# A change to a kernel

A Trainium2 kernel in raw Bass. Each change is traced through the code before it is run; then its result is given, and at the end why.

## The inputs

The reference program's inputs, by name, type and shape:

~~~text
x: float32 [4, 512, 512]
fside_BxSx1_0: float32 [4, 512, 1]
cond_2048: float32 [4, 512]
L1_cond_ada_w: float32 [512, 3072]
L1_cond_ada_b: float32 [3072]
L1_cond_qkv_w: float32 [512, 6144]
L1_cond_qkv_b: float32 [6144]
L1_cond_out_w: float32 [2048, 512]
L1_cond_out_b: float32 [512]
L1_cond_ffn_w1: float32 [512, 2048]
L1_cond_ffn_b1: float32 [2048]
L1_cond_ffn_w2: float32 [2048, 512]
L1_cond_ffn_b2: float32 [512]
~~~

## The kernel

This version passes the check below. Parts that the changes do not touch are left out, as marked.

~~~python
from contextlib import ExitStack
import numpy as np
import concourse.bass as bass
from concourse import mybir
F32 = mybir.dt.float32
F32R = mybir.dt.float32r
I32 = mybir.dt.int32
U16 = mybir.dt.uint16
BF16 = mybir.dt.bfloat16
F16 = mybir.dt.float16
ALU = mybir.AluOpType
ACT = mybir.ActivationFunctionType
AX = mybir.AxisListType
P = 128
B, T, D = 4, 512, 512
# ... lines 16 to 20 left out
C = D // P
NT = T // P
KC = F // P
HALF = 1024
# ... lines 25 to 34 left out
ROWS = (slice(0, T // 2), slice(T // 2, T))
# ... lines 36 to 40 left out
BANKS = {"out": (7, 4, 5, 6, 7), "mlp_out": (4, 5, 6, 7), "mlp_in": (4, 5, 6, 7, 0, 1, 2, 4, 5, 0, 1, 6, 7, 2, 0, 1)}
def mlp_in_users(bank, before=KC):
    return 1 + max((f for f in range(before) if BANKS["mlp_in"][f] == bank), default=-1)
# ... lines 44 to 71 left out
def places():
# ... lines 73 to 76 left out
    for h in range(H):
        place[qk_half(h)] = (1, h % 2)
# ... lines 79 to 84 left out
def qk_half(h):
    if h < 2:
        return 2 + h
    if h < 14:
        return 4 + 6 * ((h - 2) // 4) + 2 + (h - 2) % 4
    return 24 + h - 14
# ... lines 91 to 115 left out
def is_t0(t):
    return isinstance(t, int) and t == 0
def count_split(t):
    return FIRST_V if is_t0(t) else NCOUNT
def unit(step):
    return UNIT if step >= LEVEL else 1.0
def first_splits(h):
    halves = [qk_half(h + 2)] if h + 2 < H else [unit_half(1, h + 2 - H)]
# ... lines 124 to 132 left out
def block_kernel(nc, x, cond, weights, ada_w, cols, out):
    ctx = ExitStack()
    with ctx:
# ... lines 136 to 148 left out
        xm = new("xm", [P, NT, D], F32)
        adj = new("adj", [P, NT, D], F32)
        rank = adj[:, :, :].rearrange("p i d -> p (i d)")
        keys = rank.bitcast(I32)
        keys16 = rank.bitcast(U16).rearrange("p (n s) -> p n s", s=2)
        xT = new("xT", [P, 2, C, T], F32R)
# ... lines 155 to 159 left out
        adaw = at("adaw", [P, C, 6 * D], F32, act_at)
        prob_at = room(NT * T * 4)
        prob = at("prob", [P, NT, T], F32, prob_at)
        xr = at("xr", [P, NT, D], F32, prob_at)
        pt_at = room(2 * NT * T * 4)
        probT = at("probT", [P, 2, NT, T], F32R, pt_at)
        low = at("low", [P, NT * T], F32, pt_at)
        eqm = at("eqm", [P, NT * T], BF16, pt_at + NT * T * 4)
# ... lines 168 to 171 left out
        gate_row = at("gate_row", [P, 2, D], F32, v_at)
        z = at("z", [P, NT, D], F32, v_at + 8192)
        x2 = at("x2", [P, NT, D], F32, v_at + 16384)
# ... lines 175 to 188 left out
        before = new("before", [P, P], F16)
        ada = new("ada", [P, 6 * C, B], F32)
        ada1 = new("ada1", [P, 2 * C], F32)
# ... lines 192 to 216 left out
        need = new("need", [P, 1], F32)
# ... lines 218 to 228 left out
        gate_rows = nc.dram_tensor("gate_rows", (B * 2 * C, P), F32, kind="Internal").ap()
        by_rows = weights[unit_half(8, 0):unit_half(8, 0) + 8].rearrange("(u j) p n -> j p u n", j=2)
        bank = [ctx.enter_context(nc.psum_tensor(f"bank{i}", [P, 512], F32)) for i in range(8)]
# ... lines 232 to 243 left out
        q_done, k_done, v_done, pv_done = sem("q_done"), sem("k_done"), sem("v_done"), sem("pv_done")
# ... lines 245 to 251 left out
        zt_done, xt_full, xt_hi, xt_lo = sem("zt_done"), sem("xt_full"), sem("xt_hi"), sem("xt_lo")
        xt_lo0, xm_first = sem("xt_lo0"), sem("xm_first")
# ... lines 254 to 261 left out
        ties_counted, ranks_ready, xm_ready = sem("ties_counted"), sem("ranks_ready"), sem("xm_ready")
# ... lines 263 to 279 left out
        def desk(k):
# ... lines 281 to 284 left out
            return xT[:, :, :, :].rearrange("p a c t -> p (a c t)")[:, at:at + 2 * HALF]\
# ... lines 286 to 291 left out
        def w_wait(eng, b, n):
            if is_first(b) and n in PRE:
                eng.wait_ge(w_in[PLACE[n]], 16 * (w_credit(PLACE[n]) + before_in_place(n, PRE) + 1))
            elif is_first(b):
                eng.wait_ge(w_ready, AT[n] + 1)
            else:
                eng.wait_ge(w_in[PLACE[n]], b * (16 * USES[PLACE[n]]) + 16 * (TURN[n] + 1))
        @block.sync
        def _(sp):
# ... lines 301 to 333 left out
            def load_qk(b, h):
                if h >= 2:
                    load_split(b, qk_half(h), k_done, b * H + (h - 1))
                else:
                    load_split(b, qk_half(h), y2_tile, b * OUT_TILES)
            def load_unit_half(b, u, half):
# ... lines 340 to 342 left out
                elif u == 1:
                    load_split(b, n, k_done, b * H + (H - 1 + half))
# ... lines 345 to 355 left out
            def load_x(b):
                sp.dma_start(rank, seq(x_seq, b)).then_inc(xn_in, 16)
# ... lines 358 to 372 left out
            def load_gate_row(b):
                wait_apart(sp, y_added, b + 1)
                rows = gate_rows.rearrange("(b k) p -> b (k p)", b=B)
                sp.dma_start(gate_row[:, :, :].rearrange("p k d -> p (k d)"), rows[b:b + 1].to_broadcast([P, 2 * D]))\
# ... lines 377 to 386 left out
            def first_sequence():
# ... lines 388 to 390 left out
                wait_apart(sp, xm_ready, 1)
# ... lines 392 to 421 left out
            def sequence(b, last=False):
# ... lines 423 to 426 left out
                if not last:
                    wait_apart(sp, xm_ready, b + 1)
# ... lines 429 to 456 left out
            for i in range(NT):
                sp.dma_start(rank[:, i * T:(i + 1) * T], x_seq[0][:, i * T:(i + 1) * T]).then_inc(x0_in[i], 16)
# ... lines 459 to 471 left out
        def _(pool):
# ... lines 473 to 480 left out
            pool.drain()
# ... lines 482 to 485 left out
            nc.gpsimd.affine_select(out=before[:, :], in_=ones[:, :], compare_op=ALU.is_gt, fill=0.0,
# ... lines 487 to 493 left out
            def split_lo(k):
                region, half = PLACE[ORDER[k]]
                span = slice(half * HALF, (half + 1) * HALF)
                pool.wait_ge(w_hi, k + 1)
                nc.gpsimd.tensor_tensor(w[:, region, 1, span], wraw[:, k % 2, :],
                                        w[:, region, 0, span].bitcast(F32), ALU.subtract)\
# ... lines 500 to 506 left out
            def first_rows_lo(b):
                for c in range(C):
                    pool.wait_ge(xt_full, (b * LNS + 2) * C + (c + 1))
                    pool.wait_ge(xt_hi, (b * LNS + 2) * C + (c + 1))
                    nc.gpsimd.tensor_tensor(xT[:, 1, c, ROWS[0]], tmp[:, c, ROWS[0]],
                                            xT[:, 0, c, ROWS[0]].bitcast(F32), ALU.subtract).then_inc(xt_lo0, 1)
            def scale_low():
                nc.gpsimd.tensor_scalar(low[:, :], keys16[:, :, 0], UNIT, None, ALU.mult).then_inc(low_scaled, 1)
            def split_on_desk(k):
# ... lines 516 to 523 left out
                nc.gpsimd.tensor_tensor(desk(k)[:, 1, :], wraw[:, k % 2, :], desk(k)[:, 0, :].bitcast(F32),
                                        ALU.subtract).then_inc(w_ready, 1)
            def finish_modulation():
                ada_b = small[:, COLS["ada_b"][0]:COLS["ada_b"][1]]
                pool.wait_ge(ada_raw, 1)
                wait_apart(pool, xm_first, 1)
                nc.gpsimd.tensor_tensor(ada[:, :, :], ada[:, :, :],
                                        ada_b.unsqueeze(2).to_broadcast([P, 6 * C, B]), ALU.add)
                pool.drain()
                for part in (1, 4):
                    nc.gpsimd.tensor_scalar(ada[:, part * C:(part + 1) * C, :], ada[:, part * C:(part + 1) * C, :],
                                            1.0, None, ALU.add)
                pool.drain()
                nc.gpsimd.tensor_copy(ada1[:, :], ada[:, 0:2 * C, 0]).then_inc(ada_ready, 1)
# ... lines 538 to 583 left out
        def _(act_e):
# ... lines 585 to 589 left out
            def topk_count(t, step):
                at = count_split(t)
                src = keys16[:, at:, 1] if step < LEVEL else low[:, at:]
# ... lines 593 to 598 left out
            def topk_sides(t):
                act_e.wait_ge(cand_ready, t * (STEPS + 1) + STEPS + 1)
                with nc.allow_low_precision(reason=EXACT):
                    nc.scalar.activation(signs[:, :], low[:, :], ACT.Sign, bias=cand[:, :], scale=-1.0,
# ... lines 603 to 606 left out
                nc.scalar.activation(low[:, :], low[:, :], ACT.Identity, bias=far_cand[:, :], scale=FAR / unit(LEVEL))\
                    .then_inc(far_ready, 1)
            def ln_root(k, lo=0, hi=NT):
                act_e.wait_ge(var_ready, k + 1)
                nc.scalar.activation(std[:, lo:hi], meanvar[:, lo:hi, 1], ACT.Sqrt, bias=eps[:, :])\
                    .then_inc(std_ready, 1)
            def ln_hi(k, shift, scale1, rows=slice(0, T), root_at=None):
                for c in range(C):
                    if c == root_at:
                        ln_root(k + 1, NT // 2, NT)
                    act_e.wait_ge(zt_done, k * C + (c + 1))
                    nc.scalar.activation(xT[:, 0, c, rows], bank[c][:, rows], ACT.Identity,
                                         bias=shift[:, c:c + 1], scale=scale1[:, c:c + 1]).then_inc(xt_hi, 1)
                    nc.scalar.activation(tmp[:, c, rows], bank[c][:, rows], ACT.Identity,
                                         bias=shift[:, c:c + 1], scale=scale1[:, c:c + 1]).then_inc(xt_full, 1)
# ... lines 622 to 638 left out
            def split_qk(b, h):
                if h >= 2:
                    split_hi(b, qk_half(h), k_done, b * H + (h - 1))
                else:
                    split_hi(b, qk_half(h), y2_tile, b * OUT_TILES)
            def split_unit(b, u, *halves_of_it):
                for half in halves_of_it or (0, 1):
# ... lines 646 to 648 left out
                    elif u == 1:
                        split_hi(b, n, k_done, b * H + H)
# ... lines 651 to 668 left out
            def qk_part(b, h):
                act_e.wait_ge(q_done, b * H + (h + 1))
# ... lines 671 to 673 left out
                act_e.wait_ge(k_done, b * H + (h + 1))
# ... lines 675 to 714 left out
            def sequence(b, last=False):
# ... lines 716 to 741 left out
                ln_root(b * LNS + 2, 0, NT // 2)
                ln_hi(b * LNS + 2, ada2[:, C:2 * C], ada2[:, 2 * C:3 * C], ROWS[0], C - 1)
                split_unit(b, 5, 0)
                ln_hi(b * LNS + 3, ada2[:, C:2 * C], ada2[:, 2 * C:3 * C], ROWS[1])
# ... lines 746 to 763 left out
                for u in range(4):
                    for r in range(4):
# ... lines 766 to 769 left out
                        if 4 * u + r >= GELU_LAG:
                            next_count(("mlp_out", u, r))
                        if (u, r) == (0, 2):
                            split_unit(b, 10, 0)
                        elif (u, r) == (1, 2):
                            split_unit(b, 11, 0)
                        elif (u, r) == (2, 0):
                            split_unit(b, 11, 1)
                            if not last:
                                ln_root(b * LNS + LNS + 1)
                        elif not last and (u, r) in ((2, 3), (3, 1)):
                            split_v(b + 1, 0, u - 2)
                if not last:
                    ln_hi(b * LNS + LNS + 1, ada1[:, 0:C], ada1[:, C:2 * C])
            act_e.dma_start(small[:, :], cols).then_inc(small_in, 16)
            act_e.dma_start(tb[:, :], cond[0:1, :].to_broadcast([P, T])).then_inc(tb_in, 16)
            act_e.wait_ge(consts_ready, CONSTS)
            nc.scalar.activation(table[:, :], ident[:, 0:1], ACT.Exp)
            topk_exp(0)
            act_e.wait_ge(small_in, 16)
            for step in range(STEPS):
                topk_count(0, step)
            topk_sides(0)
            act_e.wait_ge(ada_done, 1)
            nc.scalar.copy(ada[:, :, :].rearrange("p m b -> p (m b)"), bank[0][:, 0:6 * C * B]).then_inc(ada_raw, 1)
            ln_root(0, 0, NT // 2)
            act_e.wait_ge(ada_ready, 1)
            act_e.wait_ge(gates_turned, 1)
            nc.scalar.copy(gate_t[:, :], bank[4][0:B * 2 * C, 0:P]).then_inc(gates_copied, 1)
            for i in range(DESKS):
                act_e.wait_ge(desk_saved[i], 16 * len(range(i, len(PRE), DESKS)))
            ln_hi(0, ada1[:, 0:C], ada1[:, C:2 * C], ROWS[0], C // 2)
            ln_hi(1, ada1[:, 0:C], ada1[:, C:2 * C], ROWS[1])
            sequence(0)
            for b in range(1, B - 1):
                sequence(b)
            sequence(B - 1, last=True)
        @block.vector
        def _(dve):
            V = nc.vector
            def count(t, step):
                end = count_split(t)
                src = keys16[:, :end, 1] if step < LEVEL else low[:, :end]
                with nc.allow_low_precision(reason=EXACT):
                    V.tensor_scalar(passed_v[:, :end], src, cand[:, :], None, op0=ALU.is_ge, op1=ALU.add,
                                    accum_out=cnt_v[:, :]).then_inc(counted_v, 1)
                if is_t0(t):
                    far = TOP_BIT / (1 << step % LEVEL) / 2 * unit(step)
                    V.tensor_scalar(bounds[:, 0:1], cand[:, :], -far, None, ALU.add)
                    V.tensor_scalar(bounds[:, 1:2], cand[:, :], far, None, ALU.add)
                    dve.drain()
            def start_level(t, step):
                V.memset(cand[:, :], (TOP_BIT - 0.5) * unit(step)).then_inc(cand_ready, 1)
                dve.drain()
                count(t, step)
            def topk_rowmax(t):
                if t:
                    dve.wait_ge(xn_in, t * 16)
                for i in range(NT):
                    if not t:
                        dve.wait_ge(x0_in[i], 16)
                    V.tensor_reduce(nxmax[:, i:i + 1], adj[:, i, :], AX.X, ALU.max, negate=True)\
                        .then_inc(xmax_ready, 1)
# ... lines 833 to 836 left out
            def topk_adj(t, lo, hi):
                dve.wait_ge(xexp_done, t * NT + hi)
                V.reciprocal(rinv[:, lo:hi], nxsum[:, lo:hi])
                dve.drain()
                for i in range(lo, hi):
                    V.tensor_scalar(factor[:, i:i + 1], rinv[:, i:i + 1], scur[:, i:i + 1], None, ALU.mult)
                dve.drain()
# ... lines 844 to 847 left out
                dve.drain()
            def topk_keys(t, lo, hi):
                for i in range(lo, hi):
                    dve.wait_ge(diag_done, t * NT + i + 1)
                    part = keys[:, i * T:(i + 1) * T]
                    V.tensor_scalar(flip, part, 31, -(1 << 31), ALU.arith_shift_right, ALU.bitwise_or)
                    dve.drain()
                    V.tensor_tensor(part, part, flip, ALU.bitwise_xor)
                    dve.drain()
            def topk_step(t, step):
                topk_move(t, step)
                if step % LEVEL != LEVEL - 1:
                    count(t, step + 1)
            def topk_move(t, step):
                dve.wait_ge(total_ready, t * STEPS + (step + 1))
                bit = TOP_BIT / (1 << step % LEVEL)
                if is_t0(t):
                    move = V.tensor_scalar(cand[:, :], total(step)[:, 0:1], bounds[:, 0:1], bounds[:, 1:2],
                                           ALU.max, ALU.min)
                else:
                    bit *= unit(step)
                    V.tensor_scalar(step_up[:, :], total(step)[:, 1:2], 0.5, float(KTOP - P * NCOUNT // 2) - 0.5,
                                    ALU.mult, ALU.add)
                    dve.drain()
                    V.tensor_scalar(step_up[:, :], total(step)[:, 0:1], step_up[:, :], bit, ALU.is_gt, ALU.mult)
                    dve.drain()
                    move = V.tensor_scalar(cand[:, :], cand[:, :], step_up[:, :], -bit / 2, ALU.add, ALU.add)
                if step != LEVEL - 1:
                    move.then_inc(cand_ready, 1)
                dve.drain()
                if step == LEVEL - 1:
                    if is_t0(t):
                        dve.wait_ge(low_scaled, 1)
                    V.scalar_tensor_tensor(low[:, :], keys16[:, :, 1], cand[:, :], low[:, :], ALU.subtract, ALU.add)
                    dve.drain()
                    start_level(t, step + 1)
                elif step == STEPS - 1:
                    with nc.allow_low_precision(reason=EXACT):
# ... lines 886 to 905 stand in the diff
            def row_stats(src, part, lo, hi, tiles=range(NT)):
                for i in tiles:
                    V.bn_stats(stats[:, i, part, :], src[:, i, lo:hi])
            def normalise(k, src, parts, lo=0, hi=NT):
                take_moments(lo, hi, parts)
                scale_rows(k, src, lo, hi)
            def take_moments(lo, hi, parts):
                dve.drain()
                for i in range(lo, hi):
                    ins = V.bn_aggr(meanvar[:, i, :], stats[:, i, 0:parts, :].rearrange("p a s -> p (a s)"))
                ins.then_inc(var_ready, 1)
                dve.drain()
                for i in range(lo, hi):
                    V.tensor_scalar(var[:, i:i + 1], meanvar[:, i, 1:2], EPS, None, ALU.add)
                dve.drain()
            def scale_rows(k, src, lo, hi):
                dve.wait_ge(std_ready, k + 1)
                V.reciprocal(rstd[:, lo:hi], std[:, lo:hi])
                dve.drain()
                V.tensor_tensor(newt[:, lo:hi], rstd[:, lo:hi], rstd[:, lo:hi], ALU.mult)
                dve.drain()
                V.scalar_tensor_tensor(newt[:, lo:hi], newt[:, lo:hi], -0.5, var[:, lo:hi], ALU.mult, ALU.mult)
                dve.drain()
                V.scalar_tensor_tensor(rstd[:, lo:hi], newt[:, lo:hi], 1.5, rstd[:, lo:hi], ALU.add, ALU.mult)
                dve.drain()
                for i in range(lo, hi):
                    V.tensor_scalar(z[:, i, :], src[:, i, :], meanvar[:, i, 0:1], rstd[:, i:i + 1],
                                    ALU.subtract, ALU.mult).then_inc(z_ready, 1)
            def modulate_lo(k, rows=slice(0, T), done=xt_lo):
                for c in range(C):
                    dve.wait_ge(xt_full, k * C + (c + 1))
                    dve.wait_ge(xt_hi, k * C + (c + 1))
                    V.tensor_tensor(xT[:, 1, c, rows], tmp[:, c, rows], xT[:, 0, c, rows].bitcast(F32),
                                    ALU.subtract).then_inc(done, 1)
            def v_part(b, idx):
                dve.wait_ge(v_hi, b * H + (idx + 1))
                bk = bank[4 + idx] if idx < 4 else bank[7]
                V.scalar_tensor_tensor(v[:, (idx // 4) % 2, 1, idx % 4, :], bk[:, :], V_DOWN,
                                       v[:, (idx // 4) % 2, 0, idx % 4, :].bitcast(F32), ALU.mult, ALU.subtract)\
                    .then_inc(v_lo, 1)
            def biased_lo(dst, src, bias, hi):
                return V.scalar_tensor_tensor(dst, src, bias, hi.bitcast(F32), ALU.add, ALU.subtract)
# ... lines 948 to 968 left out
            def head(b, h, last):
                k = b * H + h
                for i in range(NT):
                    dve.wait_ge(scores, b * (H * NT) + (h * NT + i + 1))
                    V.reduce_max(rowmax[:, i:i + 1], bank[i][:, :], AX.X)
                    dve.drain()
# ... lines 975 to 981 left out
                for pair in range(PAIRS):
                    two = slice(2 * pair, 2 * pair + 2)
# ... lines 984 to 986 left out
                    dve.drain()
                    V.reciprocal(rinv[:, two], rowsum[:, two]).then_inc(rinv_ready, 1)
                dve.drain()
                for i in range(NT):
                    dve.wait_ge(p16_hi, k * NT + i + 1)
                    V.scalar_tensor_tensor(halves_of(h)[:, i, 1, :], prob[:, i, :], rinv[:, i:i + 1],
                                           halves_of(h)[:, i, 0, :], ALU.mult, ALU.subtract).then_inc(p16_lo, 1)
                if h + 1 < H:
                    qk_part(b, h + 1)
                dve.drain()
# ... lines 997 to 1005 left out
            def gate(gated, u, bias, gates, bk, rows=slice(0, T)):
                V.tensor_scalar(yT[:, u, rows], bk[:, rows], col(bias, u), gates[:, u:u + 1],
                                ALU.add, ALU.mult).then_inc(gated, 1)
            def hidden_lo(b, f):
                dve.wait_ge(h_hi, b * KC + (f + 1))
                V.tensor_tensor(act[:, 1, f, :], tmp[:, f % 4, :], act[:, 0, f, :].bitcast(F32),
                                ALU.subtract).then_inc(h_lo, 1)
            def sequence(b, last=False):
# ... lines 1014 to 1025 left out
                def attn_gate(u, half=0):
                    dve.wait_ge(y_done, b * Y_PIECES + (u + 1 + half))
                    gate(y_gated, u, "ob", ada2[:, 0:C], bank[BANKS["out"][u + half]],
                         ROWS[half] if u == C - 1 else slice(0, T))
                def mlp_finish(t):
# ... lines 1031 to 1033 left out
                    dve.drain()
                    V.tensor_tensor(x2[:, t, :], x2[:, t, :], bk[:, :], ALU.add).then_inc(y2_added, 1)
                def add_gated_bias():
                    dve.wait_ge(row_in, b * 16 + 16)
                    for i in range(NT):
                        V.tensor_tensor(x2[:, i, :], x2[:, i, :], gate_row[:, 1, :], ALU.add)
                    dve.drain()
                def add_back(u, base, bk, lo=0, hi=NT):
                    part = slice(u * P, (u + 1) * P)
                    return V.tensor_tensor(x2[:, lo:hi, part], base[:, lo:hi, part],
                                           bank[bk][:, 0:(hi - lo) * P].rearrange("p (i j) -> p i j", i=hi - lo),
                                           ALU.add)
                def attn_add(u, half=0):
                    dve.wait_ge(y_back, b * Y_PIECES + (u + 1 + half))
                    if u < C - 1:
                        return add_back(u, xm, u)
                    return add_back(u, xm, BACK_LAST if half else u, half * NT // 2, (half + 1) * NT // 2)
# ... lines 1051 to 1053 left out
                if not last:
                    V.tensor_scalar(low[:, :], keys16[:, :, 0], UNIT, None, ALU.mult)
# ... lines 1056 to 1066 left out
                dve.drain()
                row_stats(x2, 0, 0, D, range(0, NT // 2))
                normalise(b * LNS + 2, x2, 1, 0, NT // 2)
                attn_gate(3, 1)
                attn_add(3, 1).then_inc(y_added, 1)
                dve.drain()
                row_stats(x2, 0, 0, D, range(NT // 2, NT))
                take_moments(NT // 2, NT, 1)
                scale_rows(b * LNS + 3, x2, NT // 2, NT)
                modulate_lo(b * LNS + 3, ROWS[1])
                V.tensor_tensor(x2[:, :, :].rearrange("p i d -> p (i d)"),
                                x2[:, :, :].rearrange("p i d -> p (i d)"),
                                xm[:, :, :].rearrange("p i d -> p (i d)"), ALU.add)
                dve.drain()
                for n in range(KC + LOW_LAG):
                    step_at(mlp_place(n))
                    if n >= LOW_LAG:
                        hidden_lo(b, n - LOW_LAG)
                for u in range(4):
                    for r in range(4):
                        if 4 * u + r >= LOW_LAG:
                            step_at(("mlp_out", u, r))
                        if not last and ("mlp_out", u, r) == RANK_SLOT:
                            next_modulation(b + 1)
                            topk_mask(b + 1)
                            row_stats(xm, 0, 0, D)
                            normalise(b * LNS + LNS + 1, xm, 1)
                add_gated_bias()
                for t in range(OUT_TILES - 1):
                    mlp_finish(t)
                if not last:
                    modulate_lo(b * LNS + LNS + 1)
                mlp_finish(OUT_TILES - 1)
            def next_modulation(t):
                src = ada[:, 0:2 * C, t] if isinstance(t, int) else \
                    ada[:, 0:2 * C, bass.ds(t, 1)].rearrange("p c a -> p (c a)")
                V.tensor_copy(ada1[:, :], src)
            topk_rowmax(0)
            dve.wait_ge(small_in, 16)
            scale_s(0)
            topk_adj(0, 0, 2)
            topk_adj(0, 2, NT)
            topk_keys(0, 0, NT)
# ... lines 1110 to 1124 stand in the diff
            for b in range(1, B - 1):
                sequence(b)
            sequence(B - 1, last=True)
        @block.tensor
        def _(pe):
            def mm3(dst, w_hi_ap, w_lo_ap, x_hi_ap, x_lo_ap, first, last):
                pe.matmul(dst, w_hi_ap, x_hi_ap, start=first, stop=False)
                pe.matmul(dst, w_hi_ap, x_lo_ap, start=False, stop=False)
                return pe.matmul(dst, w_lo_ap, x_hi_ap, start=False, stop=last)
            def take_total(t, step):
                if is_t0(t) and step:
                    pe.wait_ge(cand_ready, step + 1)
                if is_t0(t):
                    pe.matmul(total(step)[:, 0:1], big[:, :], offset[:, :], start=True, stop=False)
                pe.wait_ge(counted_v, t * STEPS + (step + 1))
                pe.wait_ge(counted_s, t * STEPS + (step + 1))
                if is_t0(t):
                    pe.matmul(total(step)[:, 0:1], big[:, :], cnt_v[:, :], start=False, stop=False)
                    pe.matmul(total(step)[:, 0:1], minus_half_big[:, :], cnt_s[:, :], start=False, stop=True)\
                        .then_inc(total_ready, 1)
                else:
                    pe.matmul(total(step)[:, 0:2], ones[:, :], counts[:, :], start=True, stop=True)\
                        .then_inc(total_ready, 1)
            def take_ranks(t):
                pe.wait_ge(ties_counted, t + 1)
                pe.wait_ge(signs_summed, t + 1)
                pe.matmul(bank[3][:, 0:1], minus_half[:, :], n_eq[:, :], start=True, stop=False)
                pe.matmul(bank[3][:, 0:1], before[:, :], n_eq[:, :], start=False, stop=False)
                pe.matmul(bank[3][:, 0:1], minus_half[:, :], sign_sum[:, :], start=False, stop=True)\
                    .then_inc(ranks_ready, 1)
            def transpose_z(k, tiles=range(NT), chunks=range(C)):
                for i in tiles:
                    pe.wait_ge(z_ready, k * NT + (i + 1))
                    for c in chunks:
                        ins = pe.transpose(bank[c][:, i * P:(i + 1) * P], z[:, i, c * P:(c + 1) * P], ident[:, :])
                        if i == tiles[-1]:
                            ins.then_inc(zt_done, 1)
            def v_mm(bk, m, c):
                part, rows = slice(c * T, (c + 1) * T), slice(m * P, (m + 1) * P)
                return mm3(bk[:, :], xT[:, 0, c, rows], xT[:, 1, c, rows], w[:, 0, 0, part], w[:, 0, 1, part],
                           c == 0, c == C - 1)
            def first_v_tiles(b):
                for c in range(C):
                    if c % 2 == 0:
                        w_wait(pe, b, v_half(0, c // 2))
                    part = slice(c * T, (c + 1) * T)
                    pe.wait_ge(xt_hi, (b * LNS + 1) * C + (c + 1))
                    for m in range(NT - 1):
                        x_hi = xT[:, 0, c, m * P:(m + 1) * P]
                        pe.matmul(bank[4 + m][:, :], x_hi, w[:, 0, 0, part], start=c == 0, stop=False)
                        pe.matmul(bank[4 + m][:, :], x_hi, w[:, 0, 1, part], start=False, stop=False)
                    pe.wait_ge(xt_lo, (2 * b + 1) * C + (c + 1))
                    for m in range(NT - 1):
                        ins = pe.matmul(bank[4 + m][:, :], xT[:, 1, c, m * P:(m + 1) * P], w[:, 0, 0, part],
                                        start=False, stop=c == C - 1)
                        if c == C - 1:
                            ins.then_inc(v_done, 1)
            def v_tiles_by_rows():
                for c in range(C):
                    if c % 2 == 0:
                        w_wait(pe, 0, v_half(0, c // 2))
                    part = slice(c * T, (c + 1) * T)
                    pe.wait_ge(xt_hi, c + 1)
                    for m in range(NT // 2):
# ... lines 1189 to 1196 stand in the diff
                    for m in range(NT // 2):
                        ins = pe.matmul(bank[4 + m][:, :], xT[:, 1, c, m * P:(m + 1) * P], w[:, 0, 0, part],
# ... lines 1199 to 1204 stand in the diff
                    ins = v_mm(bank[6], NT // 2, c)
                ins.then_inc(v_done, 1)
            def v_tile(b, idx):
                q, m = idx // 4, idx % 4
                if idx >= QUAD:
                    pe.wait_ge(v_lo, b * H + idx)
                for c in range(C):
                    if m == 0 and c % 2 == 0:
# ... lines 1213 to 1218 stand in the diff
                    bk = bank[(4 if h else 1) + which]
                    if h == 1:
                        pe.wait_ge(v_lo, b * H + (which + 1))
                    for c in range(C):
                        part = slice((h % 2) * HALF + c * 2 * P + which * P, (h % 2) * HALF + c * 2 * P + which * P + P)
                        ins = mm3(bk[:, :], w[:, 1, 0, part], w[:, 1, 1, part], xT[:, 0, c, :], xT[:, 1, c, :],
                                  c == 0, c == C - 1)
                    ins.then_inc(done, 1)
            def head(b, h, last):
                pe.wait_ge(q_lo, b * H + (h + 1))
                pe.wait_ge(k_lo, b * H + (h + 1))
                if h:
                    pe.wait_ge(exp_done, b * (H * NT) + h * NT)
                for i in range(NT):
                    rows = slice(i * P, (i + 1) * P)
                    mm3(bank[i][:, :], qk[:, 0, 0, rows], qk[:, 0, 1, rows], qk[:, 1, 0, :], qk[:, 1, 1, :],
                        True, True).then_inc(scores, 1)
                step = h - FIRST_TOTAL
                if 0 <= step < HEAD_STEPS and not last:
                    pe.wait_ge(o_lo, b * H + h)
                    take_total(b + 1, step)
                if h + 1 < H:
                    qk_proj(b, h + 1)
                if h + QUAD < H:
                    v_tile(b, h + QUAD)
                elif h < H - 1:
                    if h == H - QUAD:
# ... lines 1246 to 1251 left out
            def attend(b, h, step):
# ... lines 1253 to 1259 left out
                for j in range(NT):
                    part = slice(m * P, (m + 1) * P)
                    ins = mm3(bank[6][:, :], v[:, q % 2, 0, j, part], v[:, q % 2, 1, j, part],
                              probT[:, 0, j, :], probT[:, 1, j, :], j == 0, j == NT - 1)
                ins.then_inc(pv_done, 1)
            def transpose_back(b, u, gated, back, tiles=range(NT), half=0):
                pe.wait_ge(gated, b * Y_PIECES + (u + 1 + half))
                for i in tiles:
                    bk, at = (BACK_LAST, i - NT // 2) if half else (u, i)
                    ins = pe.transpose(bank[bk][:, at * P:(at + 1) * P], yT[:, u, i * P:(i + 1) * P], ident[:, :])
                ins.then_inc(back, 1)
            def wide(b, phase, u, lo, hi, done, rows=slice(0, T), half=0):
                for kc in range(lo, hi):
                    if kc % 8 == 0:
                        w_wait(pe, b, unit_half(u, kc // 8))
                    if kc >= KC - 3:
                        pe.wait_ge(o_lo, b * H + (kc + 2))
                    part = slice(kc * P, (kc + 1) * P)
                    ins = mm3(bank[BANKS[phase][u + half]][:, rows], w[:, u % 2, 0, part], w[:, u % 2, 1, part],
                              act[:, 0, kc, rows], act[:, 1, kc, rows], kc == 0, kc == KC - 1)
                    if kc == KC - 1:
                        ins.then_inc(done, 1)
            def mlp_out(b, last):
                def out_mm(t, kc):
                    region, half = PLACE[unit_half(8 + kc // 4, kc % 4 // 2)]
                    rows = slice(t * P, (t + 1) * P)
                    parts = w[:, region, :, half * HALF:(half + 1) * HALF].rearrange("p a (u k n) -> p a u k n", u=C, k=2)
                    return mm3(bank[BANKS["mlp_out"][t]][:, :], act[:, 0, kc, rows], act[:, 1, kc, rows],
                               parts[:, 0, :, kc % 2, :], parts[:, 1, :, kc % 2, :], kc == 0, kc == KC - 1)
                for kc in range(0, KC - 4, 2):
                    w_wait(pe, b, unit_half(8 + kc // 4, kc % 4 // 2))
                    pe.wait_ge(h_lo, b * KC + (kc + 2))
                    for t in range(OUT_TILES):
# ... lines 1293 to 1295 left out
                        ins = out_mm(t, kc + 1)
                        if t == OUT_TILES - 1:
                            ins.then_inc(y2_half, 1)
                        if t % 2:
                            between(b, ("mlp_out", kc // 4, kc % 4 + t // 2), last)
                for half in range(2):
                    w_wait(pe, b, unit_half(11, half))
                pe.wait_ge(h_lo, b * KC + KC)
                for t in range(OUT_TILES):
                    for kc in range(KC - 4, KC):
                        ins = out_mm(t, kc)
                    ins.then_inc(y2_tile, 1)
# ... lines 1308 to 1317 left out
            def mlp_in(b, last):
                def mm_hi(f, c, rows):
                    part = slice(c * T + f * P, c * T + (f + 1) * P)
                    pe.matmul(bank[4 + f][:, rows], w[:, 0, 0, part], xT[:, 0, c, rows], start=c == 0, stop=False)
                    pe.matmul(bank[4 + f][:, rows], w[:, 0, 1, part], xT[:, 0, c, rows], start=False, stop=False)
                def mm_lo(f, c, rows):
                    part = slice(c * T + f * P, c * T + (f + 1) * P)
                    return pe.matmul(bank[4 + f][:, rows], w[:, 0, 0, part], xT[:, 1, c, rows], start=False,
                                     stop=c == C - 1)
                def mm(f, c, rows=slice(0, T)):
                    unit = 4 + f // 4
                    part = slice(c * T + (f % 4) * P, c * T + (f % 4 + 1) * P)
                    return mm3(bank[BANKS["mlp_in"][f]][:, rows], w[:, unit % 2, 0, part], w[:, unit % 2, 1, part],
                               xT[:, 0, c, rows], xT[:, 1, c, rows], c == 0, c == C - 1)
                for half in range(2):
                    for c in range(C):
                        if c % 2 == 0:
                            w_wait(pe, b, unit_half(4, c // 2))
                        if not half and c == C - 1:
                            pe.wait_ge(xt_full, (b * LNS + 2) * C + C - 1)
                            transpose_z(b * 2 + 1, range(NT // 2, NT), range(C - 1))
                        pe.wait_ge(xt_hi, (b * LNS + 2 + half) * C + (c + 1))
                        for f in range(4):
                            if not half and c == 0 and BANKS["mlp_in"][f] == BACK_LAST:
                                pe.wait_ge(y_added, b + 1)
                            mm_hi(f, c, ROWS[half])
                        if not half and c == C - 1:
                            pe.wait_ge(xt_full, (b * LNS + 2) * C + C)
                            transpose_z(b * 2 + 1, range(NT // 2, NT), range(C - 1, C))
                        if half:
                            pe.wait_ge(xt_lo, (2 * b + 2) * C + (c + 1))
                        else:
                            pe.wait_ge(xt_lo0, b * C + (c + 1))
                        for f in range(4):
                            ins = mm_lo(f, c, ROWS[half])
                            if half and c == C - 1:
                                ins.then_inc(f_done, 1)
                between(b, ("mlp_in", 0, 3), last)
                for f in range(4, KC):
                    if mlp_in_users(BANKS["mlp_in"][f], f):
                        pe.wait_ge(h_hi, b * KC + mlp_in_users(BANKS["mlp_in"][f], f))
                    for c in range(C):
                        if f % 4 == 0 and c % 2 == 0:
                            w_wait(pe, b, unit_half(4 + f // 4, c // 2))
                        ins = mm(f, c)
                    ins.then_inc(f_done, 1)
                    between(b, ("mlp_in", f // 4, f % 4), last)
            def sequence(b, first=False, last=False):
                if first:
                    v_tiles_by_rows()
# ... lines 1368 to 1374 stand in the diff
                for h in range(H):
                    head(b, h, last)
                wide(b, "out", 1, 0, 6, y_done)
                pe.wait_ge(exp_done, b * (H * NT) + H * NT)
                between(b, ("out", 1, 2), last)
                wide(b, "out", 1, 6, 12, y_done)
                between(b, ("out", 1, 3), last)
                wide(b, "out", 1, 12, KC - 1, y_done)
                wide(b, "out", 0, KC - 2, KC - 1, y_done)
                attend(b, H - 1, -1)
                wide(b, "out", 2, 0, 3, y_done)
                wide(b, "out", 0, KC - 1, KC, y_done)
                wide(b, "out", 1, KC - 1, KC, y_done)
                parts = (3, 6, 10, 13, KC) if first else (3, 6, 8, 10, KC)
                ahead = 0 if first else 8
                for r in range(4):
                    wide(b, "out", 2, parts[r], parts[r + 1], y_done)
                    if r == 1:
                        wide(b, "out", 3, 0, ahead // 2, y_done, ROWS[0])
                    if r < 2:
                        transpose_back(b, r, y_gated, y_back)
                    between(b, ("out", 2, r), last)
                    if r == 1:
                        wide(b, "out", 3, ahead // 2, ahead, y_done, ROWS[0])
                wide(b, "out", 3, ahead, KC, y_done, ROWS[0])
                transpose_back(b, 2, y_gated, y_back)
                wide(b, "out", 3, 0, 2, y_done, ROWS[1], 1)
                transpose_back(b, 3, y_gated, y_back, range(0, NT // 2))
                wide(b, "out", 3, 2, KC, y_done, ROWS[1], 1)
# ... lines 1404 to 1409 left out
            for step in range(STEPS):
# ... lines 1411 to 1414 left out
                if step >= ADA_STEP:
                    m = step - ADA_STEP
                    for c in range(C):
                        ins = pe.matmul(bank[0][:, m * B:(m + 1) * B], adaw[:, c, m * P:(m + 1) * P],
                                        small[:, c0 + c * B:c0 + (c + 1) * B], start=c == 0, stop=c == C - 1)
            ins.then_inc(ada_done, 1)
# ... lines 1421 to 1429 left out
            sequence(0, first=True)
# ... lines 1431 to 1433 left out
def _half_units(qkv_w, out_w, w1, w2):
# ... lines 1435 to 1439 left out
    for h in range(H):
        one = np.concatenate([q[:, :, h * DH:(h + 1) * DH], q[:, :, n + h * DH:n + (h + 1) * DH]], axis=2)
        halves[qk_half(h)] = pack(one)
# ... lines 1443 to 1445 left out
    for u in range(4):
        units = (pack(out_w.reshape(KC, P, D)[:, :, u * P:(u + 1) * P]),
                 pack(w1.reshape(C, P, F)[:, :, u * T:(u + 1) * T]),
                 pack(w2.reshape(KC, P, D)[:, :, u * P:(u + 1) * P]))
# ... lines 1450 to 1453 left out
def kernel(x, fside_BxSx1_0, cond_2048, L1_cond_ada_w, L1_cond_ada_b, L1_cond_qkv_w, L1_cond_qkv_b,
# ... lines 1455 to 1463 left out
    cols = np.concatenate([
# ... lines 1465 to 1467 left out
    arrays = {"x_in": np.ascontiguousarray(x), "cond_in": np.ascontiguousarray(cond),
              "weights_in": _half_units(qkv_w, out_w, w1, w2), "ada_w_in": np.ascontiguousarray(ada_w),
              "cols_in": np.ascontiguousarray(cols)}
# ... lines 1471 to 1473 left out
    out = nc.dram_tensor("out", (B, T, D), F32, kind="ExternalOutput").ap()
    block_kernel(nc, *args, out)
    return run_bass_kernel_spmd(nc, [arrays], core_ids=[0]).results[0]["out"]
~~~

## The check

Each version is built for the chip and then run in the instruction-level simulator with its race detector on. The run must end, and the outputs must be finite and agree with the reference within bounds. A version can fail by a data race, a semaphore race, a deadlock, NaN or inf, wrong values, a read of memory that it has not written, or a refusal by the build. The simulator fills memory that was never written with NaN and refuses most reads of bytes that still belong to an earlier tile.

## Change 1, to the kernel above

~~~diff
--- before.py
+++ after.py
@@ -886,20 +886,41 @@
                         V.tensor_scalar(eqm[:, :], low[:, :], cand[:, :], None, op0=ALU.is_equal, op1=ALU.add,
                                         accum_out=n_eq[:, :]).then_inc(ties_counted, 1)
                     dve.drain()
-            def topk_mask(t):
-                V.tensor_tensor_scan(rank, eqm[:, :], eqm[:, :], 0.0, ALU.add, ALU.max)
+            def rank_ties(cols, before=0.0):
+                V.tensor_tensor_scan(rank[:, cols], eqm[:, cols], eqm[:, cols], before, ALU.add, ALU.max)
+            def take_need(t):
                 dve.wait_ge(ranks_ready, t + 1)
                 V.tensor_scalar(need[:, :], bank[3][:, 0:1], -1.0, float(KTOP - P * NT * T // 2), ALU.mult, ALU.add)
                 dve.drain()
                 dve.wait_ge(far_ready, t * 2 + 2)
                 dve.wait_ge(xr_in, t * 16 + 16)
-                V.scalar_tensor_tensor(eqm[:, :], rank, need[:, :], low[:, :], ALU.subtract, ALU.is_le)
-                dve.drain()
-                if is_t0(t):
-                    masked_rows(0, NT // 2).then_inc(xm_first, 1)
-                else:
-                    masked_rows(0, NT).then_inc(xm_ready, 1)
-                dve.drain()
+            def mark_kept(cols):
+                V.scalar_tensor_tensor(eqm[:, cols], rank[:, cols], need[:, :], low[:, cols], ALU.subtract, ALU.is_le)
+                dve.drain()
+            def topk_mask(t):
+                rank_ties(slice(0, NT * T))
+                take_need(t)
+                mark_kept(slice(0, NT * T))
+                masked_rows(0, NT).then_inc(xm_ready, 1)
+                dve.drain()
+            def first_norm():
+                first, second = slice(0, NT * T // 2), slice(NT * T // 2, NT * T)
+                rank_ties(first)
+                take_need(0)
+                mark_kept(first)
+                masked_rows(0, NT // 2).then_inc(xm_first, 1)
+                dve.drain()
+                row_stats(xm, 0, 0, D, range(0, NT // 2))
+                normalise(0, xm, 1, 0, NT // 2)
+                rank_ties(second, rank[:, NT * T // 2 - 1:NT * T // 2])
+                dve.drain()
+                mark_kept(second)
+                modulate_lo(0, ROWS[0])
+                masked_rows(NT // 2, NT).then_inc(xm_ready, 1)
+                dve.drain()
+                row_stats(xm, 0, 0, D, range(NT // 2, NT))
+                normalise(1, xm, 1, NT // 2, NT)
+                modulate_lo(1, ROWS[1])
             def masked_rows(lo, hi):
                 return V.tensor_tensor(xm[:, lo:hi, :].rearrange("p i d -> p (i d)"),
                                        xr[:, lo:hi, :].rearrange("p i d -> p (i d)"), eqm[:, lo * D:hi * D], ALU.add)
@@ -1110,15 +1131,7 @@
             start_level(0, 0)
             for step in range(STEPS):
                 topk_step(0, step)
-            topk_mask(0)
-            row_stats(xm, 0, 0, D, range(0, NT // 2))
-            take_moments(0, NT // 2, 1)
-            masked_rows(NT // 2, NT).then_inc(xm_ready, 1)
-            scale_rows(0, xm, 0, NT // 2)
-            row_stats(xm, 0, 0, D, range(NT // 2, NT))
-            normalise(1, xm, 1, NT // 2, NT)
-            modulate_lo(0, ROWS[0])
-            modulate_lo(1, ROWS[1])
+            first_norm()
             V.memset(newt[:, :], 0.0).then_inc(o_lo, 1)
             dve.wait_ge(ada_ready, 1)
             sequence(0)
@@ -1189,8 +1202,6 @@
                         x_hi = xT[:, 0, c, m * P:(m + 1) * P]
                         pe.matmul(bank[4 + m][:, :], x_hi, w[:, 0, 0, part], start=c == 0, stop=False)
                         pe.matmul(bank[4 + m][:, :], x_hi, w[:, 0, 1, part], start=False, stop=False)
-                pe.wait_ge(xt_full, C)
-                transpose_z(0, range(NT // 2, NT))
                 for c in range(C):
                     part = slice(c * T, (c + 1) * T)
                     pe.wait_ge(xt_lo, c + 1)
@@ -1199,6 +1210,10 @@
                                         start=False, stop=c == C - 1)
                         if c == C - 1:
                             ins.then_inc(v_done, 1)
+                pe.wait_ge(xt_full, C)
+                w_wait(pe, 0, qk_half(0))
+                first_qk(ROWS[0])
+                transpose_z(0, range(NT // 2, NT))
                 for c in range(C):
                     pe.wait_ge(xt_hi, C + c + 1)
                     pe.wait_ge(xt_lo, C + c + 1)
@@ -1213,6 +1228,14 @@
                         w_wait(pe, b, v_half(q, c // 2))
                     ins = v_mm(bank[7], m, c)
                 ins.then_inc(v_done, 1)
+            def first_qk(rows):
+                for which in range(2):
+                    for c in range(C):
+                        part = slice(c * 2 * P + which * P, c * 2 * P + which * P + P)
+                        ins = mm3(bank[1 + which][:, rows], w[:, 1, 0, part], w[:, 1, 1, part],
+                                  xT[:, 0, c, rows], xT[:, 1, c, rows], c == 0, c == C - 1)
+                    if rows == ROWS[1]:
+                        ins.then_inc((q_done, k_done)[which], 1)
             def qk_proj(b, h):
                 w_wait(pe, b, qk_half(h))
                 for which, done in ((0, q_done), (1, k_done)):
@@ -1368,7 +1391,10 @@
                 else:
                     pe.wait_ge(y2_added, b * OUT_TILES - 1)
                     first_v_tiles(b)
-                qk_proj(b, 0)
+                if first:
+                    first_qk(ROWS[1])
+                else:
+                    qk_proj(b, 0)
                 if not first:
                     pe.wait_ge(y2_added, b * OUT_TILES)
                 v_tile(b, 3)
~~~

### Trace

1. The diff, hunk by hunk.
   - DVE helpers: `topk_mask` is split into `rank_ties` (a scan of `eqm` into `rank`, with an optional start value), `take_need` (reads bank 3, writes `need`, waits on `ranks_ready`, `far_ready`, `xr_in`) and `mark_kept` (writes `eqm`). The new `first_norm` orders batch 0: besides those of `take_need`, semaphores `xm_first`, `var_ready`, `std_ready`, `z_ready`, `xt_full`, `xt_hi`, `xt_lo`, `xm_ready`.
   - DVE top level: nine lines become `first_norm()`.
   - PE `v_tiles_by_rows`: the `xt_full` wait and `transpose_z(0, 2..3)` move after the xt_lo products of tiles 0 and 1. `w_wait` for qk_half(0) and `first_qk(ROWS[0])` come in before the transposes.
   - PE new `first_qk(rows)`: banks 1 and 2, `w[:, 1]`, `xT`, `q_done`, `k_done`.
   - PE `sequence`: `first_qk(ROWS[1])` replaces `qk_proj(b, 0)` for the first batch.

2. The split scan. Here C = 4 and NT = 4, so NT*T = 2048, `first` is columns 0:1024 and `second` is 1024:2048. Does the second scan start from a written value? `rank[:, 1023:1024]` is the last column of the first scan. It is F32 `[P, 1]` in SBUF, and the Trainium skill's vector page lists pointer scalars on `tensor_tensor_scan`. It also warns that a same-engine read after write is not safe by itself. `take_need`, `mark_kept` and `take_moments` all contain `dve.drain()` between the two scans, so the value has landed. Partitions start at 0 on every operand.

3. `eqm` in place. `mark_kept(first)` overwrites `eqm[:, 0:1024]`, and the second scan reads only 1024:2048, still tie flags. `mark_kept(second)` follows a drain, and its own final drain precedes `masked_rows(NT // 2, NT)`. `low` sits at `pt_at`, `eqm` at `pt_at + NT*T*4`, so they do not overlap. `need` is drained inside `take_need`. SP reloads `rank` only after `wait_apart(sp, xm_ready, 1)`, and that increment follows both scans. The data side of the split holds.

4. `topk_mask(t)` for later batches: scan, need, mark, `masked_rows(0, NT).then_inc(xm_ready, 1)`, drain. Same steps as before for t > 0.

5. Semaphores of `first_norm`, by hand.
   - `masked_rows(0, 2).then_inc(xm_first, 1)`: Pool passes `wait_apart(pool, xm_first, 1)` and can reach `ada_ready`.
   - `normalise(0, xm, 1, 0, 2)` calls `take_moments(0, 2, 1)`: the one `ins.then_inc(var_ready, 1)` stands after the loop, so `var_ready` = 1.
   - ACT `ln_root(0, 0, NT // 2)` waits `var_ready` >= 1 and gives `std_ready` = 1. DVE `scale_rows(0, ...)` waits `std_ready` >= 1, then gives `z_ready` = 2 over two tiles.
   - Second scan and `mark_kept(second)`, no waits.
   - `modulate_lo(0, ROWS[0])`: for c = 0..3, waits `xt_full` >= c+1 and `xt_hi` >= c+1.
   - Only after that come `masked_rows(2, 4)`, `row_stats` and `normalise(1, ...)`, whose `take_moments` gives `var_ready` = 2.

6. Can ACT supply `xt_full` = 4 before `var_ready` = 2? The unchanged ACT call is `ln_hi(0, ada1[:, 0:C], ada1[:, C:2 * C], ROWS[0], C // 2)`, so `root_at` = 2.
   - c = 0: `zt_done` >= 1, then `xt_hi` = 1, `xt_full` = 1.
   - c = 1: `zt_done` >= 2, then `xt_hi` = 2, `xt_full` = 2.
   - c = 2: `if c == root_at: ln_root(k + 1, NT // 2, NT)` runs first. That is `ln_root(1, 2, 4)`, whose first line is `act_e.wait_ge(var_ready, k + 1)` with k = 1, so it needs `var_ready` >= 2.
   
   DVE meanwhile does c = 0 and c = 1 of `modulate_lo(0)` and at c = 2 waits `xt_full` >= 3. ACT's queue is in order and stands at `var_ready` >= 2; DVE's is in order too and stands at `xt_full` >= 3. The increment each needs is behind the other's wait.

7. Is there another source for either count? In the printed code `var_ready` rises only in `take_moments`, once per call, and the LN numbering (`wait_ge(var_ready, k + 1)`) fits exactly one increment per k. `xt_full` rises only in `ln_hi`. In the removed top-level lines, `normalise(1, ...)` stood before `modulate_lo(0, ROWS[0])`, so `var_ready` = 2 was reached without any `xt_full`; the reordering is what reverses this. The cycle depends on no timing.

8. PE at that moment. `v_tiles_by_rows` waits `xt_hi` >= 3 at c = 2 of the first loop, which ACT never gives. PE stays there, so the new `first_qk` never runs.

9. Remaining places, briefly. `first_qk(ROWS[0])` would write columns 0:256 of banks 1 and 2 after `xt_full` >= 4, when ACT's reads of those columns are over. The later transposes and `first_qk(ROWS[1])` write columns 256:512. By the Trainium skill's PSUM page a `first_mm` clears bits and not data, and the ROWS[0] groups are already closed, so their sums survive. `first_qk(ROWS[1])` follows waits on `xt_lo` >= C + c + 1, each of which implies that ACT has read both copies of that chunk. `q_done` and `k_done` rise once each. These would stand if reached.

10. Weighing. The split scan and bank sharing close on drains and waits. The cycle between ACT's `ln_root(1)` inside `ln_hi(0)` at c = 2 and DVE's `modulate_lo(0)` at c = 2 is certain on every schedule and comes before any output of batch 0. No refusal by the build or earlier race appears in the printed lines. The forecast is that the kernel stops, with ACT waiting for `var_ready` 2 and DVE for `xt_full` 3.

Verdict before the run: it deadlocks (chance of passing: 2 in 100).

### Result

The version deadlocked.

~~~text
DeadlockException: Deadlock detected!
simulate(): machine quiescent with 50 timeline(s) still parked — deadlock:
  core 0 I-11271: parked on SemWait { wait: SyncWait { sync_type: semaphore, id: 151, ant_name: Some("xt_hi"), wait_mode: sem_ge_imm, wait_value: Some(3), wait_reg: None }, receive_overhead_ns: 29 }
  core 0 I-188: par
~~~

## Trying a fix

Step 6 found it: PE's `xt_hi` wait for 3 is parked behind ACT's `ln_root(1)` at `root_at` 2, which needs `var_ready` 2. The message is cut at I-188. ACT must finish `ln_hi(0)` first; moving DVE's moments earlier would undo the new order.

~~~diff
--- before.py
+++ after.py
@@ -799,5 +799,6 @@
             for i in range(DESKS):
                 act_e.wait_ge(desk_saved[i], 16 * len(range(i, len(PRE), DESKS)))
-            ln_hi(0, ada1[:, 0:C], ada1[:, C:2 * C], ROWS[0], C // 2)
+            ln_hi(0, ada1[:, 0:C], ada1[:, C:2 * C], ROWS[0])
+            ln_root(1, NT // 2, NT)
             ln_hi(1, ada1[:, 0:C], ada1[:, C:2 * C], ROWS[1])
             sequence(0)
~~~

ACT now raises `xt_full` to 4 without `var_ready` 2, so `modulate_lo(0, ROWS[0])` ends and `normalise(1, ...)` meets `ln_root(1)`. `std_ready` still rises once per index. The remaining risk is the newly reached `first_qk`: its earlier wait for the weights of `qk_half(0)` rests on left-out loads, and banks 1 and 2 are shared with the transposes. The printed waits cover the banks, so passing is likely. Chance of passing: 85 in 100.

The patched version passed the check.

The pass confirms that running `ln_root(1, NT // 2, NT)` after `ln_hi(0, ...)` ends the cycle; the patched version was not run on a chip. It cures the fault and keeps the change's order. It gives up the square root inside `ln_hi(0)`, whose overlap that order rules out. The weight loads rested on left-out lines. The split scan and `first_qk` passed only together, so neither is proven alone.

## Why change 1 failed

The rule, carried by the code and confirmed by the runs: an engine does not pass its own unmet wait, and a cycle of such waits never ends. The unchanged `C // 2` call was safe in the first kernel because `normalise(1, ...)` ran before `modulate_lo(0, ROWS[0])`. A chip would hang too (not run): the Trainium skill's page on debugging hangs names an unsatisfiable set of semaphore waits.

The trace in hindsight. The forecast before the first run was right. Steps 5 and 6 decided it and hold, and step 8 foretold the wait that the message prints. Step 3's claim about when SP reloads `rank` rests on left-out lines after the `xm_ready` wait. The deadlock came before `first_qk`, so that run says nothing of step 9. The patched version's pass supports, in the simulator, the split scan and the shared banks 1 and 2.

To carry over. When one engine's steps are reordered across a semaphore wait, follow the unchanged partner engine's program too, including calls tucked inside its loops such as `root_at`, and check that no increment it awaits now stands behind a wait that it can satisfy, directly or through other engines, only after its own wait is met.
